# A change to a kernel

A Trainium2 kernel in raw Bass. Each change is traced through the code before it is run; then its result is given, and at the end why.

## The inputs

From the reference program:

~~~python
kernel_name = 'mk_flamingo_gated_d1_seqx_r8_1c1614'
~~~

The reference program's inputs, by name, type and shape:

~~~text
x: float32 [64, 128, 128]
ctx_512: float32 [64, 77, 64]
g_xattn: float32 [1]
g_ffn: float32 [1]
L0_xattn_Wq: float32 [128, 128]
L0_xattn_bq: float32 [128]
L0_xattn_Wk: float32 [64, 128]
L0_xattn_bk: float32 [128]
L0_xattn_Wv: float32 [64, 128]
L0_xattn_bv: float32 [128]
L0_xattn_Wo: float32 [128, 128]
L0_xattn_bo: float32 [128]
L0_ffn_Wg: float32 [128, 8]
L0_ffn_bg: float32 [8]
L0_ffn_W1: float32 [8, 128, 512]
L0_ffn_b1: float32 [8, 512]
L0_ffn_W2: float32 [8, 512, 128]
L0_ffn_b2: float32 [8, 128]
~~~

## The kernel

This version passes the check below. Parts that the changes do not touch are left out, as marked.

~~~python
from contextlib import ExitStack
import concourse.bass as bass
from concourse import mybir
F32 = mybir.dt.float32
F32R = mybir.dt.float32r
BF16 = mybir.dt.bfloat16
I32 = mybir.dt.int32
ALU = mybir.AluOpType
ACT = mybir.ActivationFunctionType
AX = mybir.AxisListType
HEADS = 16
DK = 8
EPS = 1e-5
HI = 64
LK = 78
def at(eng, sem, value):
    if not isinstance(value, int) or value > 0:
        eng.wait_ge(sem, value)
def flamingo(nc, x, ctx_in, g_xattn, g_ffn, Wq, bq, Wk, bk, Wv, bv, Wo, bo, Wg, bg, W1, b1, W2, b2, out):
    B, T, D = x.shape
    KV, DC = ctx_in.shape[1:]
    CB = 4
# ... lines 23 to 25 left out
    HALF = HEADS // 2
    RK = KV - HI
    RR = HALF * RK
    CH = 4
    PAIR = 2 * DK
    CT = 2 * PAIR
    SCALE = float(1.0 / (DK ** 0.5))
    E, _, F = W1.shape
    FC = F // 128
    TILE = 256
    SUB = TILE // 128
# ... lines 37 to 51 left out
    with es:
        routed = nc.dram_tensor("routed", (E * REGION + E * TILE, D + 1), F32, kind="Internal").ap()
        expert_out = nc.dram_tensor("expert_out", (2 * B * T + 2 * E * TILE, D), F32, kind="Internal").ap()
        def sb(name, shape, dt=F32):
            return es.enter_context(nc.sbuf_tensor(name, shape, dt))
        def ps(name, shape, dt=F32):
            return es.enter_context(nc.psum_tensor(name, shape, dt))
        def sem(name):
            return es.enter_context(nc.semaphore(name))
        ident = sb("ident", [128, 128])
        neg_ident = sb("neg_ident", [128, 128], F32R)
        restmask = sb("restmask", [RR, HALF * DK])
# ... lines 64 to 69 stand in the diff
        gate = sb("gate", [128, 2])
        xs = sb("xs", [T, B, D])
        arena = sb("arena", [128, E * (BUNDLE + F)])
        experts = arena[:, 0:E * BUNDLE].rearrange("p (e c) -> p e c", e=E)
# ... lines 74 to 81 stand in the diff
        qst = sb("qst", [D, 2, 2, T], F32R)
        mx = sb("mx", [T, 2, HALF], F32R)
        p = sb("p", [T, 2, HALF * KV])
        pt = sb("pt", [128, 2, (CH + 1) * T])
        oT = sb("oT", [128, 2 * T])
        rden = sb("rden", [T, HALF, 2])
# ... lines 88 to 102 left out
        before = sb("before", [T, T], BF16)
# ... lines 104 to 148 left out
            if len(dims) == 2:
                return view.rearrange("p (a b) -> p a b", b=dims[1])
            return view.rearrange("p (a b c) -> p a b c", b=dims[1], c=dims[2])
# ... lines 152 to 158 stand in the diff
        xg = part(late, O_XG, 2, SUB, D + 1)
        yb = part(late, O_YB, Y_DEEP, SUB, D)
        late_keys = km[:, :, :, :, :, :].rearrange("p u t b r k -> p (u t b r k)")
# ... lines 162 to 168 left out
        misc_ps = ps("misc_ps", [128, 512])
        turned_rows = pair_ps[:, 1, T:4 * T]
        count_ps = s_ps[:, 2, CH * LK + 8:CH * LK + 8 + (XB + 1) * E]
        last_count_ps = av_ps[:, 0:(XB + 1) * E]
        table_ps = [misc_ps[0:1, 2 * T + 16:2 * T + 16 + 2 * TILES], av_ps[0:1, T:T + 2 * TILES]]
        st_ps = s_ps[:, :, :].rearrange("p (v c) n -> p v c n", v=2)
# ... lines 175 to 180 stand in the diff
        gates_done = sem("gates_done")
        wo_scaled = sem("wo_scaled")
# ... lines 183 to 197 stand in the diff
        proj_ps = sem("proj_ps")
        qh_done = sem("qh_done")
        q_done = sem("q_done")
# ... lines 201 to 208 left out
        av_done = sem("av_done")
# ... lines 210 to 260 left out
        FIRST = -CB
# ... lines 262 to 265 left out
        SPARE_BANK = 3
        ALL_CONSTS = 19
        SPLIT = 16
# ... lines 269 to 274 stand in the diff
            with eng.Fori(0, TURNS) as i:
                for u in range(XB):
                    step(i * XB + (START * XB + u), u, i + START)
            for k in range(B - XB, LATE):
                step(k, k % XB, k // XB)
        def has(k, lag):
            return not isinstance(k, int) or 0 <= k - lag < B
        def has_turn(k):
            return has(k, 0) or has(k, 3) or has(k, 5)
        def group(u, turn):
            return turn - 1 if u >= 5 else turn - 2
        def has_group(k, u):
            return not isinstance(k, int) or 0 <= group(u, k // XB) < B // XB
        def row_of(u, turn, lag):
            j = (u - lag) % XB
            g = turn - 2 if u >= lag - 2 * XB else turn - 3
# ... lines 291 to 293 left out
        def quad(k, u, turn):
            late_half = u // CB
            return turn * 2 + (1 + late_half), turn + late_half, u % CB
        def has_quad(k):
            return not isinstance(k, int) or 0 <= k // CB + 1 < QUADS
        def half_of(u, lag):
            b = (u - lag) % XB
            return (b // CB) % 2, b % CB
# ... lines 302 to 311 left out
        def has_tile(k, lag):
            return not isinstance(k, int) or 0 <= k - lag < TILES
        @block.sync
        def _(sp):
            def load_ctx(c, u):
                if c >= 2:
                    sp.wait_ge(ctxT_ps, c - 1)
                src = ctx_in[c * CB:(c + 1) * CB]
                sp.dma_start(ctx_rows[:, u, :, 0:DC], src.rearrange("b p d -> p b d")).then_inc(ctx_rows_in[u], 16)
            def load_x(n):
                at(sp, x_in, 16 * n)
                sp.dma_start(xs[:, n * XB:(n + 1) * XB, :],
                             x[n * XB:(n + 1) * XB].rearrange("b p d -> p b d")).then_inc(x_in, 16)
            def mask_keys(c, u):
                sp.wait_ge(k_done, c + 1)
                if c < 2:
                    sp.wait_ge(masks_made, 11 + c)
                else:
                    sp.wait_ge(s_done, 8 * (c - 1))
                for h in range(HEADS):
                    rows = slice(h * DK, (h + 1) * DK)
# ... lines 333 to 338 stand in the diff
                    sp.dma_start(place, W1.rearrange("e d f -> d e f")).then_inc(w1_in, 16)
                if part == 2:
                    for c in range(FC):
                        sp.dma_start(experts[:, :, O_W2 + c * D:O_W2 + (c + 1) * D],
                                     W2[:, c * 128:(c + 1) * 128, :].rearrange("e p d -> p e d")).then_inc(experts_in, 16)
                if part == 3:
                    with nc.allow_non_contiguous_dma("one bias per partition"):
                        for c in range(FC):
                            sp.dma_start(experts[:, :, O_B1 + c],
                                         b1[:, c * 128:(c + 1) * 128].rearrange("e p -> p e")).then_inc(experts_in, 16)
                    sp.dma_start(experts[:, :, O_B2:BUNDLE], b2.partition_broadcast(128)).then_inc(experts_in, 16)
# ... lines 350 to 352 left out
            for c in range(QUADS):
                if c % 2 == 0 and c // 2 + 1 < LOADS:
                    load_x(c // 2 + 1)
# ... lines 356 to 361 stand in the diff
                idx = tile_table[0:1, table, 0, i:i + 1] if isinstance(i, int) else tile_table[0:1, table, 0, bass.ds(i, 1)]
                row = sp.value_load(idx, min_val=0, max_val=E * REGION + (E - 1) * TILE)
                if not isinstance(i, int) or i >= 2:
                    sp.wait_ge(xgT_ps, i - 1)
                    sp.wait_ge(row_first_done, i - 1)
                sp.dma_start(xg[:, u], routed[bass.ds(row, TILE), :].rearrange("(p s) d -> p s d", s=SUB)).then_inc(xg_in[u], 16)
            def fill(row, n):
                rows = routed[bass.ds(row, TILE), :].rearrange("(p s) d -> p s d", s=SUB)
                sp.dma_start(rows[:, :, 0:D], empty[:, :, :]).then_inc(filled, 16)
                with nc.allow_non_contiguous_dma("one place per row"):
                    sp.dma_start(rows[:, :, D:D + 1], empty_label[:, n, :].bitcast(F32).unsqueeze(2)).then_inc(filled, 16)
            sp.wait_ge(const_made, ALL_CONSTS)
            for n in range(E):
                fill(E * REGION + n * TILE, E + n)
            sp.wait_ge(table_done, 1)
            for u in range(ROWS_DEEP):
                sp.wait_ge(scattered[u], 32 * EARLY_GROUPS)
            for i in range(EARLY):
                load_tile(0, i, i % 2)
                if 14 <= i < 14 + E:
                    e = i - 14
                    if e == 0:
                        sp.wait_ge(fill_known, 1)
                    fill(sp.value_load(fill_row[0:1, e:e + 1], min_val=0, max_val=E * REGION - TILE), e)
            sp.wait_ge(filled, 16 * 4 * E)
            sp.wait_ge(table_done, 2)
            for u in range(ROWS_DEEP):
                sp.wait_ge(scattered[u], 32 * (B // ROWS_DEEP))
            load_tile(1, EARLY, EARLY % 2)
            with sp.Fori(0, (TILES - EARLY - 1) // 2) as i:
                for u in range(2):
                    load_tile(1, i * 2 + (u + EARLY + 1), (u + EARLY + 1) % 2)
            for u in range(Y_DEEP):
                sp.wait_ge(y_out[u], 16 * SUB * ((TILES - 1 - u) // Y_DEEP + 1))
            def load_picked(c, u):
                if not isinstance(c, int):
                    sp.wait_ge(res_done, (c - (PICKS - 1)) * RB)
# ... lines 399 to 406 left out
        def _(pool):
# ... lines 408 to 448 left out
            def step(k, u, turn):
                if has_norm(k):
                    pool.wait_ge(var_done, k + 2)
                    if isinstance(k, int) and k == -1:
                        pool.wait_ge(masks_made, 4)
# ... lines 454 to 456 left out
                if has_norm(k):
                    first = 0 if has(k, 4) else 1
                    last = 2 if has(k, -1) else 1
                    rows = xs[:, k - 4:k - 3, :] if last == 1 else (
# ... lines 461 to 470 left out
                    nc.gpsimd.tensor_tensor(xn[:, u % 2, first:last, :], centred[:, first:last, :],
                                            rstd[:, k + 1, first:last].unsqueeze(2).broadcast_to([T, last - first, D]),
                                            ALU.mult).then_inc(xn_done, 1)
                if has(k, 1):
                    b = k - 1
                    if isinstance(b, int) and b == 0:
                        pool.wait_ge(bo_scaled, 1)
                    nc.gpsimd.tensor_tensor(xs[:, b, :], xs[:, b, :], bo_rows[:, :], ALU.add).then_inc(xbo_done, 1)
                if has(k, 21):
                    b = k - 21
                    _, _, d, _ = row_of(u, turn, 21)
# ... lines 482 to 489 left out
                if isinstance(k, int):
# ... lines 491 to 509 left out
                    results(i * Y_DEEP + (LATE_STEPS + u), (LATE_STEPS + u) % Y_DEEP)
        @block.scalar
# ... lines 512 to 519 stand in the diff
            act.dma_start(gate[:, 0:1], g_xattn.partition_broadcast(128)).then_inc(gates_done, 16)
            act.dma_start(gate[:, 1:2], g_ffn.partition_broadcast(128)).then_inc(gates_done, 16)
            act.dma_start(wo[:, :], Wo).then_inc(gates_done, 16)
# ... lines 523 to 525 left out
            def scale_projection():
# ... lines 527 to 529 left out
                nc.scalar.activation(wo[:, :], wo[:, :], ACT.Copy, scale=gate[:, 0:1]).then_inc(wo_scaled, 1)
                nc.scalar.activation(bo_rows[:, :], bo_rows[:, :], ACT.Copy, scale=gate[:, 0:1]).then_inc(bo_scaled, 1)
                act.wait_ge(const_made, 2)
                nc.scalar.activation(neg_ident[:, :], ident[:, :], ACT.Copy, scale=-1.0).then_inc(wo_scaled, 1)
            def step(k, u, turn):
                def exponentials(x):
                    b = k - 1
                    act.wait_ge(less_done, 2 * b + (x + 1))
                    at(act, ptB_ps, 2 * b + (x - 1))
                    scores = s_ps[:, 2 * x:2 * x + 2, 0:CH * LK].rearrange("q t (r k) -> q t r k", k=LK)
                    nc.scalar.activation(p[:, x, 0:HALF * HI].rearrange("q (t r k) -> q t r k", t=2, k=HI),
                                         scores[:, :, :, 0:HI], ACT.Exp, scale=SCALE)
                    nc.scalar.activation(p[:, x, HALF * HI:HALF * KV].rearrange("q (t r k) -> q t r k", t=2, k=RK),
                                         scores[:, :, :, HI:KV], ACT.Exp, scale=SCALE).then_inc(exp_done, 1)
                def turned(b, x):
                    act.wait_ge(ptA_ps, 2 * b + (x + 1))
                    at(act, av_done, 2 * b + (x - 1))
                    nc.scalar.activation(pt[:, x, 0:CH * T], pair_ps[:, 0, :], ACT.Copy).then_inc(ptA_sb, 1)
                if has_quad(k):
                    c, pair, phase = quad(k, u, turn)
# ... lines 550 to 570 stand in the diff
                    first = 0 if has(k, 0) else (1 if has(k, 3) else 2)
                    last = 3 if has(k, 5) else (2 if has(k, 3) else 1)
                    act.wait_ge(turn_ps, k + 1)
                    nc.scalar.activation(tT[:, first * T:last * T], turned_rows[:, first * T:last * T],
                                         ACT.Copy).then_inc(turn_sb, 1)
                if has(k, 1):
                    exponentials(0)
                if has(k, 2):
                    act.wait_ge(av_done, 2 * k - 2)
                    at(act, back_ps, k - 2)
                    nc.scalar.activation(oT[:, :], av_ps[:, 0:2 * T], ACT.Copy).then_inc(sums_sb, 1)
                if has(k, 0):
                    act.wait_ge(proj_ps, k + 1)
                    at(act, s_done, 2 * k - 2)
                    nc.scalar.activation(qst[:, u % 2, 0, :], misc_ps[:, 0:T], ACT.Identity,
# ... lines 586 to 589 left out
                if has_group(k, u) and u == 5:
                    g = group(u, turn)
                    act.wait_ge(route, g * ROUTE + 2)
                    nc.scalar.activation(probs[:, :, :], shifted[:, :, :], ACT.Exp).then_inc(gate_exp, 1)
                if has(k, 20):
                    g, j, d, uses = row_of(u, turn, 20)
                    act.wait_ge(route, g * ROUTE + 24)
                    at(act, scattered[d], uses * 32)
# ... lines 598 to 603 stand in the diff
                    e = k - SPLIT
                    if e == 0:
                        act.wait_ge(w1_in, 32)
                    nc.scalar.activation(experts[:, e, 0:F].bitcast(F32R), experts[:, e, 0:F], ACT.Copy).then_inc(w1_high, 1)
            steps(act, step)
            def tile_step(k, u):
                if has_tile(k, 0):
# ... lines 611 to 613 left out
                    rows_ps = av_ps if isinstance(k, int) and k < SPARE_BANK else misc_ps
                    nc.scalar.activation(xgT[:, u, :], rows_ps[:, 0:TILE], ACT.Copy).then_inc(xgT_high, 1)
# ... lines 616 to 632 left out
        def _(dve):
            nc.vector.memset(ctx_rows[:, :, :, DC:DC + 1], 1.0).then_inc(masks_made, 1)
            nc.vector.memset(zero_eps[:, 0:1], 0.0).then_inc(masks_made, 1)
            nc.vector.memset(zero_eps[:, 1:2], EPS).then_inc(masks_made, 1)
            nc.vector.memset(half_power[:, :], -0.5).then_inc(masks_made, 1)
            nc.vector.memset(moments[:, :, :], 1.0).then_inc(masks_made, 1)
# ... lines 639 to 647 stand in the diff
                v_rest[:, :, :, :, :].rearrange("p u b x (c s d) -> p (u b x) c s d", s=2, d=PAIR)[:, :, :, 1],
                restmask[:, :].rearrange("p (c d) -> p c d", d=PAIR).unsqueeze(1).broadcast_to(
                    [RR, 2 * CB * 2, CH, PAIR])).then_inc(masks_made, 1)
            for half in range(2):
                nc.vector.memset(km[:, half, :, :, :, :].bitcast(F32), 0.0).then_inc(masks_made, 1)
            nc.vector.memset(chosen[:, XB, :], 0.0).then_inc(masks_made, 1)
# ... lines 654 to 658 left out
            def early_table(n):
# ... lines 660 to 665 left out
                if n == 1:
                    link(nc.vector.tensor_scalar(tiles_i[:, :], tiles_i[:, :], TILE.bit_length() - 1, None,
                                                 ALU.arith_shift_right))
                    link(nc.vector.tensor_tensor(up_to[:, :, :], rank_e[:, :].unsqueeze(1).broadcast_to([T, E, E]),
                                                 rank_e[:, :].unsqueeze(2).broadcast_to([T, E, E]), ALU.is_ge))
                if n == 2:
                    link(nc.vector.tensor_copy(whole[:, :], tiles_i[:, :]))
                    link(nc.vector.tensor_tensor(up_to_tiles[:, :, :], up_to[:, :, :],
                                                 whole[:, :].unsqueeze(1).broadcast_to([T, E, E]), ALU.mult))
# ... lines 675 to 677 left out
                if n == 4:
                    link(nc.vector.scalar_tensor_tensor(out=early_first, in0=early_first, scalar=-float(TILE),
                                                        in1=region[:, :], op0=ALU.mult, op1=ALU.add))
                    link(nc.vector.scalar_tensor_tensor(out=rest_first[:, :], in0=whole[:, :], scalar=float(TILE),
                                                        in1=region[:, :], op0=ALU.mult, op1=ALU.add))
# ... lines 683 to 693 left out
            def step(k, u, turn):
# ... lines 695 to 702 left out
                def turned(b, x):
                    dve.wait_ge(ptB_ps, 2 * b + (x + 1))
                    at(dve, av_done, 2 * b + (x - 1))
                    nc.vector.tensor_copy(pt[0:RR, x, CH * T:(CH + 1) * T], pair_ps[0:RR, 1, 0:T]).then_inc(ptB_sb, 1)
# ... lines 707 to 709 left out
                def routing_mid(g):
# ... lines 711 to 749 left out
                    if u == 3:
                        dve.wait_ge(route, first + 20)
                        nc.vector.tensor_tensor(onehot[:, :, :, :], onehot[:, :, :, :],
                                                place[:, :, :].unsqueeze(2).broadcast_to([T, XB, 2, E]),
                                                ALU.mult).then_inc(route, 1)
                    if u == 4:
                        at(dve, row_x, g * XB)
                        nc.vector.tensor_copy(scale_now[:, :], rstd[:, bass.ds(g * XB + 5, XB), 0]).then_inc(route, 1)
                        nc.vector.scalar_tensor_tensor(
                            out=shift_now[:, :], in0=mean_var[:, bass.ds(g * XB + 5, XB), 0, 0], scalar=-1.0,
                            in1=rstd[:, bass.ds(g * XB + 5, XB), 0], op0=ALU.mult, op1=ALU.mult).then_inc(route, 1)
                def routing_end(g):
                    first = g * ROUTE
                    if u == 6:
                        dve.wait_ge(route, first + 4)
                        nc.vector.tensor_tensor(probs[:, :, :], probs[:, :, :], over_experts(group_stat[:, :]),
                                                ALU.mult).then_inc(route, 1)
                    if u == 7:
                        dve.wait_ge(route, first + 7)
                        nc.vector.tensor_tensor(onehot[:, :, 0, :], onehot[:, :, 0, :], ranks, ALU.mult).then_inc(route, 1)
                    if u == 0:
                        dve.wait_ge(route, first + 10)
                        nc.vector.scalar_tensor_tensor(out=probs[:, :, :], in0=onehot[:, :, 0, :], scalar=-2.0,
                                                       in1=probs[:, :, :], op0=ALU.mult, op1=ALU.add).then_inc(route, 1)
                    if u == 1:
                        dve.wait_ge(route, first + 13)
                        nc.vector.tensor_tensor(onehot[:, :, 1, :], onehot[:, :, 1, :], ranks, ALU.mult).then_inc(route, 1)
                    if u == 2:
                        dve.wait_ge(route, first + 16)
                        at(dve, count_done, g)
# ... lines 780 to 785 left out
                    if u == 4:
                        dve.wait_ge(route, first + 22)
                        at(dve, row_label, g * XB)
                        nc.vector.tensor_copy(labels[:, :, :, 1], slot_f[:, :, :]).then_inc(route, 1)
                        nc.vector.tensor_copy(labels[:, :, :, 0], result_row[:, bass.ds(g * XB, XB), :]).then_inc(route, 1)
                def places(g):
# ... lines 792 to 795 left out
                    nc.vector.tensor_tensor(place[:, :, :], now_ps[:, 0:XB * E].rearrange("p (b e) -> p b e", e=E),
                                            base[:, :].unsqueeze(1).broadcast_to([T, XB, E]), ALU.add).then_inc(route, 1)
# ... lines 798 to 804 left out
                if has_group(k, u) and u == 3:
                    places(group(u, turn))
                if has_quad(k):
                    c, _, phase = quad(k, u, turn)
                    buf = 1 - u // CB
                    if phase == 1:
                        dve.wait_ge(kh_done, c + 1)
# ... lines 812 to 829 stand in the diff
                    dve.wait_ge(stats1_done, k + 2)
                    nc.vector.sem_inc(dve_passed)
# ... lines 832 to 836 left out
                if has_norm(k):
# ... lines 838 to 841 left out
                    if isinstance(k, int) and k == -1:
                        dve.wait_ge(masks_made, 4)
                    nc.vector.sem_inc(dve_passed)
                    nc.vector.tensor_tensor(mean_var[:, k + 1, :, :], moments[:, :, :],
                                            zero_eps[:, :].unsqueeze(1).broadcast_to([T, 2, 2]), ALU.add).then_inc(var_done, 1)
                if has(k, 1):
                    maxima(1)
                if has_group(k, u):
                    routing_mid(group(u, turn))
                if has(k, 0):
                    dve.wait_ge(qh_done, k + 1)
                    nc.vector.scalar_tensor_tensor(out=qst[:, u % 2, 1, :], in0=misc_ps[:, 0:T], scalar=bq_col[:, 0:1],
                                                   in1=qst[:, u % 2, 0, :].bitcast(F32), op0=ALU.add,
                                                   op1=ALU.subtract).then_inc(q_done, 1)
                if has(k, 3):
# ... lines 857 to 859 left out
                    nc.vector.tensor_tensor(xs[:, b, :], misc_ps[:, T:2 * T], xs[:, b, :], ALU.add).then_inc(x2_done, 1)
                if has(k, 5):
                    b = k - 5
                    dve.wait_ge(proj_ps, k + 1)
                    if isinstance(b, int) and b == 0:
                        dve.wait_ge(wg_in, 32)
                    if has_group(k, u) and u == 5:
                        dve.wait_ge(route, group(u, turn) * ROUTE + 2)
# ... lines 868 to 872 left out
                if has(k, 2):
                    b = k - 2
                    back = av_ps[:, 2 * T:4 * T].rearrange("p (j s h d) -> p j s h d", j=HALF, s=2, d=DK)
# ... lines 876 to 878 left out
                    at(dve, turn_ps, k)
                    nc.vector.tensor_tensor(
                        cc[:, u % 2, :].rearrange("p (j h d) -> p j h d", j=HALF, d=DK), back[:, :, 0],
                        rden[:, :, :].unsqueeze(3).broadcast_to([T, HALF, 2, DK]), ALU.mult).then_inc(cc_done, 1)
                if has(k, -2):
                    if u == XB - 2:
                        dve.wait_ge(x_in, turn * 16 + 32)
# ... lines 886 to 897 left out
                if has_group(k, u):
                    routing_end(group(u, turn))
                if has(k, 20):
                    g, j, d, uses = row_of(u, turn, 20)
                    dve.wait_ge(route, g * ROUTE + ROUTE)
                    at(dve, scattered[d], uses * 32)
# ... lines 904 to 906 left out
                if SPLIT < k <= SPLIT + E:
                    e = k - SPLIT - 1
# ... lines 909 to 926 stand in the diff
                late = cum[:, E:2 * E]
                late_first = first_row[:, E:2 * E]
# ... lines 929 to 938 left out
                if t == 8:
                    link(nc.vector.tensor_tensor(tiles_f[:, :], tiles_f[:, :], whole[:, :], ALU.subtract))
                    link(nc.vector.tensor_tensor(up_to_tiles[:, :, :], up_to[:, :, :],
                                                 tiles_f[:, :].unsqueeze(1).broadcast_to([T, E, E]), ALU.mult))
                if t == 9:
                    link(nc.vector.tensor_reduce(late, up_to_tiles[:, :, :], AX.X, ALU.add))
                    link(nc.vector.tensor_scalar(late, late, cum[:, E - 1:E], None, ALU.add))
                if t == 10:
                    link(nc.vector.tensor_tensor(late_first, late, tiles_f[:, :], ALU.subtract))
                    link(nc.vector.scalar_tensor_tensor(out=late_first, in0=late_first, scalar=-float(TILE),
                                                        in1=rest_first[:, :], op0=ALU.mult, op1=ALU.add))
# ... lines 950 to 953 left out
                if t == 12:
                    link(nc.vector.tensor_tensor(reached_by[:, :], reached[:, :], row_step[:, :], ALU.mult))
                    link(nc.vector.tensor_reduce(tile_f[:, 0:1], reached_by[:, :], AX.X, ALU.add))
                    link(nc.vector.tensor_tensor(tile_f[:, 0:1], tile_f[:, 0:1], tile_rows[:, :], ALU.add))
                if t == 13:
                    link(nc.vector.tensor_tensor(reached_by[:, :], reached[:, :], expert_step[:, :], ALU.mult))
# ... lines 960 to 974 left out
            dve.wait_ge(av_done, 2 * B)
            dve.wait_ge(experts_in, 16 * (1 + 2 * FC))
            dve.wait_ge(w1_split, E)
            def tile_step(k, u):
# ... lines 979 to 992 left out
                if has_tile(k, 2):
# ... lines 994 to 1002 left out
                    nc.vector.tensor_tensor(yb[:, w], pair_ps[:, v, 0:TILE].rearrange("p (s d) -> p s d", s=SUB),
                                            wbuf[:, v, O_B2:BUNDLE].unsqueeze(1).broadcast_to([128, SUB, D]), ALU.add).then_inc(y_done, 1)
# ... lines 1005 to 1012 left out
                if isinstance(k, int):
                    late_table(k - 3)
            tile_steps(dve, step, tile_step, Y_DEEP)
            with dve.Fori(0, B // RB // PICKS) as i:
                for u in range(PICKS):
                    c = i * PICKS + u
                    dve.wait_ge(picked_in[u], i * 16 + 16)
                    for w in range(2):
                        done = res_chain if w == 0 else res_done
                        for j in range(RB):
# ... lines 1023 to 1025 left out
                            nc.vector.scalar_tensor_tensor(
                                out=xs[:, b, :], in0=picked[:, u, j, w * D:(w + 1) * D], scalar=weight[:, b, w:w + 1],
                                in1=xs[:, b, :], op0=ALU.mult, op1=ALU.add).then_inc(done, 1)
        @block.tensor
        def _(pe):
# ... lines 1031 to 1037 left out
            def quad_read(k, u, turn):
                c, _, phase = quad(k, u, turn)
                if phase == 0:
                    pe.wait_ge(ctxT_sb, c + 1)
# ... lines 1042 to 1051 stand in the diff
                    last = nc.tensor.transpose(table_ps[n][:, a * TILES:(a + 1) * TILES], tile_f[0:TILES, a:a + 1],
                                               ident[0:TILES, 0:TILES])
                return last
            def step(k, u, turn):
                def scores():
# ... lines 1057 to 1060 left out
                    pe.wait_ge(km_in[half], (turn if u == 0 else turn + 1) * KM_IN)
                    at(pe, exp_done, 2 * b)
                    if has_group(k, u) and u == 3:
                        counts(group(u, turn))
                    for n, (qpart, kpart) in enumerate(((0, 0), (1, 0), (0, 1))):
                        for t in range(4):
                            rows = slice(32 * t, 32 * t + 32)
                            last = nc.tensor.matmul(s_ps[:, t, 0:CH * LK], qst[rows, v, qpart, :],
                                                    km[rows, half, kpart, j].rearrange("p r k -> p (r k)"),
# ... lines 1070 to 1072 left out
                def counts(g, now_ps=count_ps):
# ... lines 1074 to 1076 left out
                    for j in range(XB):
                        last = nc.tensor.matmul(now_ps[:, (j + 1) * E:], ones[:, :],
                                                chosen[:, j, :].unsqueeze(1).broadcast_to([T, XB - j, E]),
                                                start=False, stop=True, skip_group_check=True)
                    last.then_inc(count_done, 1)
                def less_maxima(x):
                    b = k - 1
                    pe.wait_ge(max_done, 2 * b + (x + 1))
                    if isinstance(b, int) and b == 0:
                        pe.wait_ge(wo_scaled, 2)
                    for t in range(2):
                        last = nc.tensor.matmul(
                            s_ps[:, 2 * x + t, 0:CH * LK], neg_ident[:, :],
                            mx[:, x, t * CH:(t + 1) * CH].unsqueeze(2).broadcast_to([T, CH, LK]),
                            start=False, stop=True, skip_group_check=True)
                    last.then_inc(less_done, 1)
                def turn_weights(b, x):
                    pe.wait_ge(exp_done, 2 * b + (x + 1))
                    at(pe, ptA_sb, 2 * b + x)
                    for c in range(CH):
# ... lines 1097 to 1099 left out
                    at(pe, ptB_sb, 2 * b + x)
                    nc.tensor.transpose(pair_ps[0:RR, 1, 0:T], p[:, x, 4 * T:4 * T + RR], ident[:, :]).then_inc(ptB_ps, 1)
                def weighted(x):
                    b = k - 2
# ... lines 1104 to 1116 stand in the diff
                    c, pair, phase = quad(k, u, turn)
                    buf = 1 - u // CB
                    if not isinstance(k, int) or k >= 1:
                        projections_read(k - 1)
                    elif k > FIRST:
                        quad_read(k - 1, (u - 1) % XB, -1)
                    if phase == 0:
                        pe.wait_ge(ctx_rows_in[buf], pair * 16 + 16)
                        for j in range(CB):
                            last = nc.tensor.transpose(misc_ps[0:DC + 1, j * KV:(j + 1) * KV], ctx_rows[:, buf, j, :],
                                                       ident[0:KV, 0:KV])
                        last.then_inc(ctxT_ps, 1)
                    if phase == 1:
                        if isinstance(k, int) and k < 0:
# ... lines 1131 to 1150 stand in the diff
                    pe.wait_ge(exp_done, 2 * B)
                    counts(group(u, turn), last_count_ps if k >= B + XB else count_ps)
                if has(k, 2):
# ... lines 1154 to 1172 left out
                if has_turn(k):
                    if has_quad(k):
                        quad_read(k, u, turn)
# ... lines 1176 to 1178 left out
                    if isinstance(k, int) and k == TURN_TABLE + 1:
                        pe.wait_ge(table_done, 1)
                    if has(k, 0):
                        if isinstance(k, int) and k == 0:
                            pe.wait_ge(q_weights_in, 32)
                        last = nc.tensor.matmul(misc_ps[:, 0:T], wq[:, :], tT[:, 0:T], start=True, stop=True)
                    if has(k, 3):
                        last = nc.tensor.matmul(misc_ps[:, T:2 * T], tT[:, T:2 * T], wo[:, :], start=True, stop=True)
# ... lines 1187 to 1204 left out
            pe.wait_ge(masks_made, 10)
            steps(pe, step)
            def tile_step(k, u):
                if has_tile(k, 0):
                    pe.wait_ge(xg_in[u], (k // 2) * 16 + 16 if isinstance(k, int) else (k - u) * 8 + 16)
# ... lines 1210 to 1274 left out
~~~

## The check

Each version is built for the chip and then run in the instruction-level simulator with its race detector on. The run must end, and the outputs must be finite and agree with the reference within bounds. A version can fail by a data race, a semaphore race, a deadlock, NaN or inf, wrong values, a read of memory that it has not written, or a refusal by the build. The simulator fills memory that was never written with NaN and refuses most reads of bytes that still belong to an earlier tile.

## Change 1, to the kernel above

~~~diff
--- before.py
+++ after.py
@@ -64,6 +64,7 @@
         wq = sb("wq", [D, D])
         bq_col = sb("bq_col", [D, 1])
         wk = sb("wk", [DC + 1, D])
+        wv_in = sb("wv_in", [DC + 1, D])
         wv = sb("wv", [DC + 1, D])
         wo = sb("wo", [D, D])
         bo_rows = sb("bo_rows", [T, D])
@@ -74,8 +75,7 @@
         w1_low = arena[:, E * BUNDLE:E * (BUNDLE + F)]
         ctx_rows = sb("ctx_rows", [KV, 2, CB, DC + 1])
         ctxT = sb("ctxT", [DC + 1, CB * KV])
-        ctx_pairs = sb("ctx_pairs", [DC + 1, CB, 2 * HI])
-        ctx_rest = sb("ctx_rest", [DC + 1, CB, RR])
+        v_rows = sb("v_rows", [KV, CB, 2, 2, CT])
         kst = sb("kst", [128, 2, 2, CB * KV], F32R)
         km = sb("km", [128, 2, 2, CB, CH, LK], F32R)
         v_rest = sb("v_rest", [RR, 2, CB, 2, 128])
@@ -152,7 +152,7 @@
         O_XG = max(2 * BUNDLE + 2 * FC * TILE, PICKS * RB * 2 * D)
         O_YB = O_XG + 2 * SUB * (D + 1)
         late = sb("late", [128, O_YB + Y_DEEP * SUB * D])
-        v_pairs = late[:, 0:2 * CB * HALF * CT].rearrange("p (u b j c) -> p u b j c", u=2, b=CB, j=HALF)
+        v_pairs = late[:, 0:2 * CB * HALF * CT].rearrange("p (u b x s d c) -> p u b x s d c", u=2, b=CB, x=2, s=4, d=DK)
         wbuf = part(late, 0, 2, BUNDLE)
         hT = part(late, 2 * BUNDLE, 2, FC, TILE)
         picked = part(late, 0, PICKS, RB, 2 * D)
@@ -175,6 +175,7 @@
         const_made = sem("const_made")
         masks_made = sem("masks_made")
         kv_weights_in = sem("kv_weights_in")
+        wv_done = sem("wv_done")
         q_weights_in = sem("q_weights_in")
         x_in = sem("x_in")
         ctx_rows_in = [sem(f"ctx_rows_in{u}") for u in range(2)]
@@ -183,15 +184,14 @@
         bo_scaled = sem("bo_scaled")
         ctxT_ps = sem("ctxT_ps")
         ctxT_sb = sem("ctxT_sb")
-        copies_done = sem("copies_done")
         k_ps = sem("k_ps")
         kh_done = sem("kh_done")
         k_done = sem("k_done")
-        v_pairs_ps = sem("v_pairs_ps")
+        v_ps = sem("v_ps")
         v_even_done = sem("v_even_done")
         v_odd_done = sem("v_odd_done")
-        v_rest_ps = sem("v_rest_ps")
-        v_rest_done = sem("v_rest_done")
+        v_rows_done = sem("v_rows_done")
+        v_in = [sem(f"v_in{u}") for u in range(2)]
         km_in = [sem(f"km_in{u}") for u in range(2)]
         turn_ps = sem("turn_ps")
         turn_sb = sem("turn_sb")
@@ -269,6 +269,7 @@
         START = 4
         TURNS = B // XB - 1 - START
         KM_IN = 16 * HEADS
+        V_IN = 16 * (HALF + 1)
         def steps(eng, step):
             for k in range(FIRST, START * XB):
                 step(k, k % XB, k // XB)
@@ -333,6 +334,20 @@
                     sp.dma_start(km[rows, u, :, :, h % CH, 0:KV].bitcast(F32).rearrange("p t j k -> p (t j) k"),
                                  kst[rows, u, :, :].bitcast(F32).rearrange("p t (j k) -> p (t j) k", k=KV)
                                  ).then_inc(km_in[u], 16)
+            def place_values(c, u):
+                sp.wait_ge(v_odd_done, c + 1)
+                sp.wait_ge(v_rows_done, c + 1)
+                if c == 0:
+                    sp.wait_ge(masks_made, 9)
+                if c >= 2:
+                    sp.wait_ge(av_done, 8 * c - 8)
+                sp.dma_start(v_pairs[HI:128, u, :, :, 1].rearrange("p b x d c -> p (b x) (d c)"),
+                             v_rows[0:HI, :, :, 1].rearrange("p b x c -> p (b x) c")).then_inc(v_in[u], 16)
+                blocks = v_rest[:, u].rearrange("p b x (c s d) -> p (b x) c s d", s=4, d=DK)
+                heads = v_rows[HI:KV].rearrange("p b x s (c d) -> p (b x) s c d", c=CH)
+                for h in range(HALF):
+                    with nc.allow_non_contiguous_dma("the values of one head"):
+                        sp.dma_start(blocks[h * RK:(h + 1) * RK, :, h // 2, h % 2, :], heads[:, :, h % 2, h // 2, :]).then_inc(v_in[u], 16)
             def load_experts(part):
                 if part < 2:
                     place = experts[:, :, 0:F] if part == 0 else w1_low.rearrange("p (e f) -> p e f", e=E)
@@ -356,6 +371,7 @@
                 if c + 2 < QUADS:
                     load_ctx(c + 2, c % 2)
                 mask_keys(c, c % 2)
+                place_values(c, c % 2)
                 if c in (2, 3, 5, 7):
                     load_experts((2, 3, 5, 7).index(c))
             def load_tile(table, i, u):
@@ -512,8 +528,8 @@
         def _(act):
             act.dma_start(wk[0:DC, :], Wk).then_inc(kv_weights_in, 16)
             act.dma_start(wk[DC:DC + 1, :], bk.rearrange("(a n) -> a n", a=1)).then_inc(kv_weights_in, 16)
-            act.dma_start(wv[0:DC, :], Wv).then_inc(kv_weights_in, 16)
-            act.dma_start(wv[DC:DC + 1, :], bv.rearrange("(a n) -> a n", a=1)).then_inc(kv_weights_in, 16)
+            act.dma_start(wv_in[0:DC, :], Wv).then_inc(kv_weights_in, 16)
+            act.dma_start(wv_in[DC:DC + 1, :], bv.rearrange("(a n) -> a n", a=1)).then_inc(kv_weights_in, 16)
             act.dma_start(wq[:, :], Wq).then_inc(q_weights_in, 16)
             with nc.allow_non_contiguous_dma("one bias per partition"):
                 act.dma_start(bq_col[:, :], bq.rearrange("(p a) -> p a", a=1)).then_inc(q_weights_in, 16)
@@ -550,21 +566,26 @@
                     buf = 1 - u // CB
                     if phase == 0:
                         act.wait_ge(ctxT_ps, c + 1)
-                        at(act, copies_done, 2 * c)
+                        at(act, v_ps, c)
                         nc.scalar.activation(ctxT[:, :], misc_ps[0:DC + 1, 0:CB * KV], ACT.Copy).then_inc(ctxT_sb, 1)
                     if phase == 1:
                         act.wait_ge(k_ps, c + 1)
                         at(act, km_in[buf], pair * KM_IN)
                         nc.scalar.activation(kst[:, buf, 0, :], misc_ps[:, 0:CB * KV], ACT.Copy).then_inc(kh_done, 1)
                     if phase == 2:
-                        act.wait_ge(v_pairs_ps, c + 1)
+                        act.wait_ge(v_ps, c + 1)
                         if isinstance(c, int) and c == 0:
                             act.wait_ge(masks_made, 9)
                         at(act, av_done, 8 * c - 8)
                         nc.scalar.activation(
-                            v_pairs[0:HI, buf].rearrange("p b j c -> p (b j) c")[:, :, 0:DK],
-                            misc_ps[0:HI, :].rearrange("p (j c) -> p j c", c=2 * DK)[:, :, 0:DK],
+                            v_pairs[0:HI, buf, :, :, 0].rearrange("p b x d c -> p (b x) (d c)"),
+                            misc_ps[0:HI, :].rearrange("p (a s c) -> p a s c", s=2, c=CT)[:, :, 0],
                             ACT.Copy).then_inc(v_even_done, 1)
+                        at(act, v_in[u // CB], (turn + 1) * V_IN)
+                        nc.scalar.activation(
+                            v_rows[0:HI, :, :, 1].rearrange("p b x c -> p (b x) c"),
+                            misc_ps[0:HI, :].rearrange("p (a s c) -> p a s c", s=2, c=CT)[:, :, 1],
+                            ACT.Copy).then_inc(v_odd_done, 1)
                 if has(k, 2):
                     turned(k - 2, 1)
                 if has_turn(k):
@@ -598,6 +619,12 @@
                     nc.scalar.activation(nrow[:, d, :, 0:D], xs[:, k - 20, :].unsqueeze(1).broadcast_to([T, 2, D]),
                                          ACT.Identity, bias=shift_now[:, j:j + 1],
                                          scale=scale_now[:, j:j + 1]).then_inc(row_x, 1)
+                if isinstance(k, int) and k == FIRST:
+                    act.wait_ge(kv_weights_in, 64)
+                    for x in range(2):
+                        nc.scalar.activation(
+                            wv[:, :].rearrange("p (a d c) -> p a d c", d=DK, c=CH)[:, 2 * x:2 * x + 2],
+                            wv_in[:, :].rearrange("p (x c s d) -> p x s d c", x=2, s=2, d=DK)[:, x], ACT.Copy).then_inc(wv_done, 1)
                 if isinstance(k, int) and k == -1:
                     scale_projection()
                 if isinstance(k, int) and SPLIT <= k < SPLIT + E:
@@ -639,9 +666,9 @@
             nc.vector.memset(v_pairs[:, :, :, :, :], 0.0).then_inc(masks_made, 1)
             nc.vector.memset(v_rest[:, :, :, :, :], 0.0).then_inc(masks_made, 1)
             dve.wait_ge(masks_made, 6)
-            pairs = v_pairs.rearrange("p u b j c -> p (u b j) c")
-            nc.vector.memset(pairs[0:HI, :, PAIR:PAIR + DK], 1.0).then_inc(masks_made, 1)
-            nc.vector.memset(pairs[HI:128, :, PAIR + DK:CT], 1.0).then_inc(masks_made, 1)
+            pairs = v_pairs.rearrange("p u b x s d c -> p (u b x) s (d c)")
+            nc.vector.memset(pairs[0:HI, :, 2], 1.0).then_inc(masks_made, 1)
+            nc.vector.memset(pairs[HI:128, :, 3], 1.0).then_inc(masks_made, 1)
             dve.wait_ge(const_made, 5)
             dve.wait_ge(masks_made, 7)
             nc.vector.tensor_copy(
@@ -812,18 +839,11 @@
                         nc.vector.tensor_tensor(kst[:, buf, 1, :], misc_ps[:, 0:CB * KV], kst[:, buf, 0, :].bitcast(F32),
                                                 ALU.subtract).then_inc(k_done, 1)
                     if phase == 2:
-                        dve.wait_ge(v_pairs_ps, c + 1)
-                        at(dve, av_done, 8 * c - 8)
-                        nc.vector.tensor_copy(
-                            v_pairs[HI:128, buf].rearrange("p b j c -> p (b j) c")[:, :, DK:2 * DK],
-                            misc_ps[HI:128, :].rearrange("p (j c) -> p j c", c=2 * DK)[:, :, DK:2 * DK]).then_inc(v_odd_done, 1)
-                    if phase == 3:
-                        dve.wait_ge(v_rest_ps, c + 1)
-                        nc.vector.tensor_tensor(
-                            v_rest[:, buf].rearrange("p b x (c s d) -> p (b x) c s d", s=2, d=PAIR)[:, :, :, 0],
-                            misc_ps[0:RR, :].rearrange("p (a c d) -> p a c d", c=CH, d=PAIR),
-                            restmask[:, :].rearrange("p (c d) -> p c d", d=PAIR).unsqueeze(1).broadcast_to(
-                                [RR, 2 * CB, CH, PAIR]), ALU.mult).then_inc(v_rest_done, 1)
+                        dve.wait_ge(v_ps, c + 1)
+                        if c >= 1:
+                            dve.wait_ge(v_in[(c - 1) % 2], ((c - 1) // 2 + 1) * V_IN)
+                        nc.vector.tensor_copy(v_rows[HI:KV, :, :, :, :].rearrange("p b x s (c d) -> p (b x s) c d", c=CH),
+                                              misc_ps[HI:KV, :].rearrange("p (a d c) -> p a c d", d=DK, c=CH)).then_inc(v_rows_done, 1)
                 if has_norm(k):
                     at(dve, var_done, k + 1)
                 if has(k, -1):
@@ -909,18 +929,6 @@
                     dve.wait_ge(w1_high, e + 1)
                     low = w1_low[:, e * F:(e + 1) * F]
                     nc.vector.tensor_tensor(low.bitcast(F32R), low, experts[:, e, 0:F], ALU.subtract).then_inc(w1_split, 1)
-                if has_quad(k):
-                    c, _, phase = quad(k, u, turn)
-                    if phase == 0:
-                        dve.wait_ge(ctxT_sb, c + 1)
-                        at(dve, v_rest_ps, c)
-                        rows = ctxT[:, :].rearrange("p (b k) -> p b k", b=CB)
-                        nc.vector.tensor_copy(
-                            ctx_pairs[:, :, :].rearrange("p b (i k) -> p b i k", i=2),
-                            rows[:, :, 0:HI].unsqueeze(2).broadcast_to([DC + 1, CB, 2, HI])).then_inc(copies_done, 1)
-                        nc.vector.tensor_copy(
-                            ctx_rest[:, :, :].rearrange("p b (h k) -> p b h k", h=HALF),
-                            rows[:, :, HI:KV].unsqueeze(2).broadcast_to([DC + 1, CB, HALF, RK])).then_inc(copies_done, 1)
             for k in range(FIRST, LATE):
                 step(k, k % XB, k // XB)
             def late_table(t):
@@ -1042,10 +1050,8 @@
                 if phase == 1:
                     pe.wait_ge(k_done, c + 1)
                 if phase == 2:
-                    pe.wait_ge(v_even_done, c + 1)
                     pe.wait_ge(v_odd_done, c + 1)
-                if phase == 3:
-                    pe.wait_ge(v_rest_done, c + 1)
+                    pe.wait_ge(v_rows_done, c + 1)
             def turn_table(n):
                 pe.wait_ge(tile_columns, n + 1)
                 for a in range(2):
@@ -1104,13 +1110,14 @@
                     buf, j = half_of(u, 2)
                     if x == 0:
                         at(pe, cc_done, b)
+                        pe.wait_ge(v_in[buf], (turn if u < 2 else turn + 1) * V_IN)
                     pe.wait_ge(ptA_sb, 2 * b + (x + 1))
                     pe.wait_ge(ptB_sb, 2 * b + (x + 1))
                     nc.tensor.matmul(av_ps[:, x * T:(x + 1) * T], v_rest[:, buf, j, x, :], pt[0:RR, x, 4 * T:5 * T],
                                      start=True, stop=False, skip_group_check=True)
                     for c in range(CH):
                         last = nc.tensor.matmul(av_ps[c * CT:(c + 1) * CT, x * T:(x + 1) * T],
-                                                v_pairs[:, buf, j, x * CH + c, :], pt[:, x, c * T:(c + 1) * T],
+                                                v_pairs[:, buf, j, x, :, :, c].rearrange("p s d -> p (s d)"), pt[:, x, c * T:(c + 1) * T],
                                                 start=False, stop=True, skip_group_check=True)
                     last.then_inc(av_done, 1)
                 if has_quad(k):
@@ -1131,20 +1138,12 @@
                             pe.wait_ge(kv_weights_in, 64)
                         nc.tensor.matmul(misc_ps[:, 0:CB * KV], wk[:, :], ctxT[:, :], start=True, stop=True).then_inc(k_ps, 1)
                     if phase == 2:
-                        pe.wait_ge(copies_done, 2 * c + 2)
+                        if isinstance(k, int) and k < 0:
+                            pe.wait_ge(wv_done, 2)
                         for j in range(CB):
-                            last = nc.tensor.matmul(
-                                misc_ps[:, j * D:(j + 1) * D],
-                                ctx_pairs[:, j, :], wv[:, :],
-                                start=True, stop=True)
-                        last.then_inc(v_pairs_ps, 1)
-                    if phase == 3:
-                        for j in range(CB):
-                            last = nc.tensor.matmul(
-                                misc_ps[0:RR, j * D:(j + 1) * D],
-                                ctx_rest[:, j, :], wv[:, :],
-                                start=True, stop=True)
-                        last.then_inc(v_rest_ps, 1)
+                            last = nc.tensor.matmul(misc_ps[0:KV, j * D:(j + 1) * D], ctxT[:, j * KV:(j + 1) * KV],
+                                                    wv[:, :], start=True, stop=True)
+                        last.then_inc(v_ps, 1)
                 if has(k, 1):
                     scores()
                 elif has_group(k, u) and u == 3:
~~~

### Trace

1. The hunks, in order.
   - SBUF: `wv_in` [DC+1, D] is added. `ctx_pairs` and `ctx_rest` leave, and `v_rows` [KV, CB, 2, 2, CT] arrives.
   - View `v_pairs` over `late` changes from (u b j c) to (u b x s d c).
   - Semaphores: `wv_done`, `v_ps`, `v_rows_done` and `v_in[2]` are added. `copies_done`, `v_pairs_ps`, `v_rest_ps` and `v_rest_done` are removed. `V_IN = 16 * (HALF + 1)`.
   - SP: `place_values` moves `v_rows` into `v_pairs` and `v_rest` with 9 DMAs per quad, called after `mask_keys`.
   - ACT: weights load into `wv_in`, phases 0 and 2 change, and a permuting copy makes `wv`.
   - DVE: ones memsets use the new view. Phase 2 writes `v_rows[HI:KV]`. Phase 3 and the context copies are removed.
   - PE: `quad_read`, `weighted` and phase 2 change, and phase 3 is removed.

2. Space. `v_rows` is 4·2·2·32·4 = 2048 bytes per partition and `wv_in` is 512. `ctx_pairs` gives back 4·128·4 = 2048 and `ctx_rest` gives back 16·RR bytes. Growth is at most 512 bytes less 16·RR, so no sum is needed. The view size is 2·4·2·4·8·4 = 2048 elements, equal to 2·CB·HALF·CT.

3. Weight permutation. ACT waits `kv_weights_in` 64, which is four DMAs of 16, so all rows of `wk` and `wv_in` have landed. The target `(a d c)` with d=8, c=4 gives a=4. Slice `2x:2x+2` has shape [2, 8, 4]. The source `(x c s d) -> p x s d c` at x is also [2, 8, 4]. Column a·32 + d·4 + c of `wv`, with a = 2x+s, therefore holds head 8x+2c+s, element d. Two increments meet `pe.wait_ge(wv_done, 2)` at k = -2. ACT makes the copies at k = -4, before its phase 2. Closed.

4. Values product. `ctxT[:, j*KV:(j+1)*KV]` is stationary and `wv` is moving, so the result [KV, 128] goes to columns j·128. The four use 512 fp32 columns, one bank, and nothing accumulates. `misc_ps[KV row, j*128 + a*32 + d*4 + c]` now holds values in (d c) order inside each 32-column group.
   Can `ctxT` be overwritten too early? ACT phase 0 waits `v_ps` ≥ c, hence the last product of quad c-1; the key product is earlier on PE, whose matmuls complete in program order. Closed.

5. Even and odd values. ACT writes `v_pairs[0:HI, buf, :, :, 0]`, shape [64, 8, 32], from a source whose `[:, :, 0]` is [64, 8, 32]. Both are in (d c) order. The odd copy into `v_rows[0:HI, :, :, 1]` matches likewise, and the DMA moves it as [64, 8, 32] to partitions 64 to 127.
   The stationary slice `[:, buf, j, x, :, :, c]` takes s·8+d with steps 32 and 4, which merge because 8·4 = 32. Its 32 columns are even value, odd value, low ones, high ones, the order of the old view. Closed.

6. Is the misc bank freed correctly without `v_even_done` in `quad_read`? `v_odd_done` is incremented by the later ACT instruction, and the Trainium skill's PSUM page states that the ScalarE queue is strict FIFO. The kernel already publishes two exponentials through the second one's `exp_done`. ACT reads partitions 0 to 63 and DVE reads 64 upward, different quadrants of the bank, which the PSUM page says may be accessed together. Closed.

7. `v_in` counts. Each placement gives 1 + 8 DMAs, or 144 = V_IN.
   - c=0 on ACT: turn=-1, threshold 0, skipped.
   - c=1: u=2, turn 0, `v_in[0]` ≥ 144, quad 0 placed.
   - c=2: u=6, turn 0, `v_in[1]` ≥ 144, quad 1 placed.
   - DVE at c=3: `v_in[0]` ≥ (2//2+1)·144 = 288, quad 2 placed.
   - PE at u=2, turn t: batch 8t, quad 2t, buffer 0, (t+1)·144. At u=1: batch 8t-1, quad 2t-1, buffer 1, t·144.

   Every wait asks for a full group, and the next group on the same semaphore waits for `av_done` 8c-8, after PE has consumed the previous one. Closed.

8. Could SP stall the pipeline? Quad c is projected at k = 4c-2. Its placement waits for `av_done` 8(c-1), finished by PE at k = 4c-3, and its consumer is at k = 4c+2. ACT at 4c-2 needs placement c-1, whose inputs were ready at k = 4c-6. `load_ctx(c+2)` follows placement c-1 only. No cycle appears.

9. Initial contents of the destinations. `masks_made` reaches 9 after the memsets of `v_pairs`, `v_rest` and both ones blocks. The tenth increment, the mask copy into `v_rest`, is earlier on DVE than `v_rows_done`. The DMA writes blocks s=0,1 of 8 columns; the mask copy writes columns 16 to 31. They are disjoint. The `v_pairs` memset still names a contiguous 2048-element region, now through more axes; whether the builder merges them is not shown. Left there.

10. The rest values. The DMA reads `heads = v_rows[HI:KV].rearrange("p b x s (c d) -> p (b x) s c d", c=CH)`, then `heads[:, :, h % 2, h // 2, :]`. It therefore expects group offset c·8 + d. The destination `blocks[h*RK:(h+1)*RK, :, h // 2, h % 2, :]` is right: row block h, columns (h//2)·32 + (h%2)·8 + d, the old nonzero block of `restmask`.

    The producer is the DVE copy. Its output is `"p b x s (c d) -> p (b x s) c d"`, shape [RK, 16, 4, 8]. Its input is `misc_ps[HI:KV, :].rearrange("p (a d c) -> p a d c", d=DK, c=CH)`, shape [RK, 16, 8, 4]. Does anything exchange d and c? The input rearrange keeps the axes in order, so it only splits. Both sides are contiguous runs of 512 elements.

    Element n goes to element n: `v_rows` group offset d·4+c holds (d, c). For c=0, d=1 the DMA reads offset 1, which is d=0, c=1: head 8x+2+s, element 0 instead of head 8x+s, element 1. For c=3, d=7 the offset is 31, which is correct; offset 0 is correct too, and most others are not.

11. Is the copy refused instead? The 4-by-8 and 8-by-4 trailing axes differ, but the element counts agree at 512 per partition. The Trainium skill's SBUF page describes an operand as a start address with step/count pairs, and its DVE operand page requires the number of writes to match the destination pattern; 512 equals 512. The builder is seen to accept differing shapes of equal count on matmul, `s_ps[..., 0:CH*LK]` against `[T, CH, LK]`. For `tensor_copy` no shape check is printed, so refusal stays possible but unshown.

12. Effect. All keys from HI to KV, in every batch, head and row, contribute scrambled values to the `v_rest` product. The denominators are intact, so the outputs stay finite. The error reaches `oT`, `cc`, `xs` and then the routing.

13. Weighing. Synchronisation, counts and the early-key layout close. The missing exchange of d and c in the `v_rows[HI:KV]` copy is certain on every schedule. The forecast is finite, wrong values; a build refusal over the unequal trailing axes is the main alternative.

Verdict before the run: it gives wrong values (chance of passing: 4 in 100).

### Result

The version passed the check. It also gave the right result on a Trainium2 chip.

## Why change 1 passed

A near version failed with a data race:

~~~text
PsumBankConflict: PSUM bank conflict (core 0): Activation READ(misc_ps) and the earlier DVE READ(misc_ps) both use PSUM bank 7, partitions 0-31, and nothing orders them: the earlier instruction is DVE instruction #15 and engine Activation is only synchronized with DVE instructions through #14.
Prior Instruction I-4969 : DVE TensorCopy wait:S[v_ps]>=1 out=[dt.float32@v_rows_set+32:[[512, 64], [64, 8], [1, 32]]] in=[dt.float32@misc_ps_set+32:[[512, 64], [64, 8], [1, 32]]]  update:S[v_rows_done]++1
[cut]
~~~

From that version to this one:

~~~diff
--- before.py
+++ after.py
@@ -190,4 +190,5 @@
         v_ps = sem("v_ps")
         v_even_done = sem("v_even_done")
+        v_odd_done = sem("v_odd_done")
         v_rows_done = sem("v_rows_done")
         v_in = [sem(f"v_in{u}") for u in range(2)]
@@ -335,5 +336,6 @@
                                  ).then_inc(km_in[u], 16)
             def place_values(c, u):
-                sp.wait_ge(v_rows_done, 2 * c + 2)
+                sp.wait_ge(v_odd_done, c + 1)
+                sp.wait_ge(v_rows_done, c + 1)
                 if c == 0:
                     sp.wait_ge(masks_made, 9)
@@ -580,4 +582,9 @@
                             misc_ps[0:HI, :].rearrange("p (a s c) -> p a s c", s=2, c=CT)[:, :, 0],
                             ACT.Copy).then_inc(v_even_done, 1)
+                        at(act, v_in[u // CB], (turn + 1) * V_IN)
+                        nc.scalar.activation(
+                            v_rows[0:HI, :, :, 1].rearrange("p b x c -> p (b x) c"),
+                            misc_ps[0:HI, :].rearrange("p (a s c) -> p a s c", s=2, c=CT)[:, :, 1],
+                            ACT.Copy).then_inc(v_odd_done, 1)
                 if has(k, 2):
                     turned(k - 2, 1)
@@ -836,6 +843,4 @@
                         if c >= 1:
                             dve.wait_ge(v_in[(c - 1) % 2], ((c - 1) // 2 + 1) * V_IN)
-                        nc.vector.tensor_copy(v_rows[0:HI, :, :, 1].rearrange("p b x c -> p (b x) c"),
-                                              misc_ps[0:HI, :].rearrange("p (a s c) -> p a s c", s=2, c=CT)[:, :, 1]).then_inc(v_rows_done, 1)
                         nc.vector.tensor_copy(v_rows[HI:KV, :, :, :, :].rearrange("p b x s (c d) -> p (b x s) c d", c=CH),
                                               misc_ps[HI:KV, :].rearrange("p (a d c) -> p a c d", d=DK, c=CH)).then_inc(v_rows_done, 1)
@@ -1046,6 +1051,6 @@
                     pe.wait_ge(k_done, c + 1)
                 if phase == 2:
-                    pe.wait_ge(v_even_done, c + 1)
-                    pe.wait_ge(v_rows_done, 2 * c + 2)
+                    pe.wait_ge(v_odd_done, c + 1)
+                    pe.wait_ge(v_rows_done, c + 1)
             def turn_table(n):
                 pe.wait_ge(tile_columns, n + 1)
~~~

The easiest place to break was the reading of the one `misc_ps` bank that holds the values product. In the near version the Vector engine copied `misc_ps[0:HI, :]` into `v_rows[0:HI, :, :, 1]`, and the Scalar engine read the same partitions for the even values. Both waited for `v_ps`, and neither waited for the other.

The message prints the earlier instruction, I-4969: a DVE TensorCopy over 64 partitions into `v_rows` at offset 32. That is the copy removed here. The later one is named only as an Activation read of `misc_ps`; likely it is the even-value copy.

The rule is in the message (bank 7, partitions 0-31, nothing orders them) and in the PSUM page of the Trainium skill: two engines on one bank and 32-partition quadrant collide, reads against reads included.

Here both halves of `misc_ps[0:HI, :]` are read by the Scalar engine, one after the other. The Vector engine keeps only `misc_ps[HI:KV, :]`. Since `HI = 64` is a quadrant boundary, the two engines share no quadrant.

The bank's next writer is held by `pe.wait_ge(v_odd_done, c + 1)` and `pe.wait_ge(v_rows_done, c + 1)`. The first covers the even copy too, as the earlier instruction on a strict FIFO queue.

The trace in hindsight. Step 10 went wrong. It quoted the input of the rest copy as `"p (a d c) -> p a d c"` and concluded that nothing exchanges d and c. The version that passed holds `misc_ps[HI:KV, :].rearrange("p (a d c) -> p a c d", d=DK, c=CH)`, an unchanged line of the diff from the near version.

With it both operands are [RK, 16, 4, 8]. The copy reads offset d·4 + c and writes c·8 + d, the layout that `heads` expects. The element walk of step 10, the unequal axes of step 11, the damage of step 12 and the certainty claimed in step 13 all fall with it. The keyword order `d=DK, c=CH` only gives sizes; the right side of the pattern had to be compared letter by letter with the output's `c d`.

Step 6 did find the quadrant split that decides the case. It also pointed to the exponentials of the passing code, which are only a precedent that the check accepts; the FIFO queue is the ground. The counts of step 7 hold: 9 DMAs of 16 make 144.

To carry over. When a change splits the evacuation of one PSUM bank between the Scalar and Vector engines, check that their partitions fall in different 32-partition quadrants or that a wait orders them, even if both only read. Where a copy permutes axes, compare the right sides of both rearrange patterns letter by letter.
